# A change to a kernel

A Trainium2 kernel in Tile for eight cores. Each change is traced through the code before it is run; then its result is given, and at the end why.

## The inputs

From the reference program:

~~~python
kernel_name = 'mk_vit_tower_d1_tok_img768_r4_baa32f'
~~~

The reference program's inputs, by name, type and shape, before any split over the cores:

~~~text
x: bfloat16 [128, 3, 64, 64]
L0_tok_W: bfloat16 [192, 768]
L0_tok_b: bfloat16 [192]
L0_attn_W_attn: bfloat16 [192, 576]
L0_attn_b_attn: bfloat16 [576]
L0_attn_W_proj: bfloat16 [192, 192]
L0_attn_b_proj: bfloat16 [192]
L0_ffn_norm_scale: bfloat16 [192]
L0_ffn_gate_w: bfloat16 [16, 192]
L0_ffn_gate_b: bfloat16 [16]
L0_ffn_mlp1_w: bfloat16 [16, 768, 192]
L0_ffn_mlp1_b: bfloat16 [16, 768]
L0_ffn_mlp2_w: bfloat16 [16, 192, 384]
L0_ffn_mlp2_b: bfloat16 [16, 192]
~~~

## The kernel

This version passes the check below.

~~~python
import math
import numpy as np
import ml_dtypes
from concourse import mybir
ACT = mybir.ActivationFunctionType
ALU = mybir.AluOpType
F32 = mybir.dt.float32
BF = mybir.dt.bfloat16
AX = mybir.AxisListType
NH, HD, T, C, E = 12, 16, 16, 192, 16
EPS = 1e-5
ALPHA = 1.702
GLU_CAP = ALPHA * 7.0 / (1.0 + math.exp(-ALPHA * 7.0))
def input_shard_spec():
    ranks = ("core_a", "core_b", "hbm")
    return {
        "x": (ranks, None, None, None),
        "L0_ffn_mlp1_w": (ranks, None, None),
        "L0_ffn_mlp2_w": (ranks, None, None),
    }
def _bf16_constants():
    parts = {}
    parts["ident"] = np.eye(128, dtype=np.float32)
    sel = np.zeros((128, 128), np.float32)
    for p in range(128):
        sel[p, (p // 16) * 16:(p // 16) * 16 + 16] = 1.0
    parts["bd"] = sel
    qm = np.zeros((128, 96), np.float32)
    for p in range(96):
        qm[p, (p // 16) * 16:(p // 16) * 16 + 16] = 1.0
    parts["qm"] = qm
    cl = np.zeros((128, 96), np.float32)
    cr = np.zeros((128, 16), np.float32)
    for j in range(16):
        cl[j, j::16] = 1.0
        cr[j, j + 1:] = -1e30
    parts["cl"] = cl
    parts["cr"] = cr
    inv = 1.0 / 10000.0 ** (np.arange(0, HD, 2, dtype=np.float32) / HD)
    fr = np.arange(T, dtype=np.float32)[:, None] * inv[None, :]
    sin = np.repeat(np.sin(fr), 2, axis=-1)
    sin[:, 0::2] *= -1.0
    st = np.zeros((128, 2, 16), np.float32)
    for p in range(96):
        st[p, 0] = sin[:, p % 16] * 0.25
        st[p, 1] = sin[:, p % 16]
    parts["sin"] = st.reshape(128, 32)
    offs, cols, o = {}, [], 0
    for k, v in parts.items():
        offs[k] = (o, o + v.shape[1])
        o += v.shape[1]
        cols.append(v)
    return offs, np.concatenate(cols, axis=1).astype(ml_dtypes.bfloat16)
def _cos_table():
    inv = 1.0 / 10000.0 ** (np.arange(0, HD, 2, dtype=np.float32) / HD)
    fr = np.arange(T, dtype=np.float32)[:, None] * inv[None, :]
    cos = np.repeat(np.cos(fr), 2, axis=-1)
    ct = np.zeros((128, 2, 16), np.float32)
    for p in range(96):
        ct[p, 0] = cos[:, p % 16] * 0.25
        ct[p, 1] = cos[:, p % 16]
    return ct.reshape(128, 32).astype(np.float32)
def kernel(tc, ins, outs):
    nc = tc.nc
    out = outs[0]
    offs, cb = _bf16_constants()
    cb_d = nc.inline_tensor(cb, name="cb")
    cos_d = nc.inline_tensor(_cos_table(), name="costab")
    with (
        tc.sbuf_pool(name="const", bufs=1) as cp,
        tc.sbuf_pool(name="act", bufs=2) as ap,
        tc.sbuf_pool(name="moe", bufs=3) as mp,
        tc.psum_pool(name="pmm", bufs=4) as pm,
        tc.psum_pool(name="ptp", bufs=2) as pt,
        tc.psum_pool(name="pacc", bufs=1) as pa,
    ):
        x_sb = cp.tile([128, 3, 512], BF, name="x_sb")
        xd = ins["x"][:, :, :, :].rearrange("b c h w -> c b (h w)")
        for c in range(3):
            nc.sync.dma_start(out=x_sb[:, c, :], in_=xd[c].rearrange("b (y f) -> b y f", y=8))
        wk = cp.tile([96, 2, 768], BF, name="wk")
        nc.scalar.dma_start(out=wk[:], in_=ins["L0_tok_W"][:, :].rearrange("(k p) f -> p k f", p=96))
        cbt = cp.tile([128, cb.shape[1]], BF, name="cbt")
        nc.scalar.dma_start(out=cbt[:], in_=cb_d[:, :])
        K = {k: cbt[:, a:b] for k, (a, b) in offs.items()}
        ident = K["ident"]
        cos = cp.tile([128, 2, 16], F32, name="cos")
        nc.scalar.dma_start(out=cos[:], in_=cos_d[:, :].rearrange("p (a t) -> p a t", a=2))
        w1n = cp.tile([128, 2, 6, 192], BF, name="w1n")
        nc.sync.dma_start(out=w1n[:], in_=ins["L0_ffn_mlp1_w"][:, :, :].rearrange("j (t p) h -> p j t h", p=128))
        w2n = cp.tile([96, 2, 2, 384], BF, name="w2n")
        nc.sync.dma_start(out=w2n[:], in_=ins["L0_ffn_mlp2_w"][:, :, :].rearrange("j (k p) i -> p j k i", p=96))
        tokb = cp.tile([1, 192], BF, name="tokb")
        nc.scalar.dma_start(out=tokb[:], in_=ins["L0_tok_b"][:].rearrange("(a c) -> a c", a=1))
        wat = cp.tile([97, 2, 576], BF, name="wat")
        nc.scalar.dma_start(out=wat[0:96], in_=ins["L0_attn_W_attn"][:, :].rearrange("(k p) f -> p k f", p=96))
        nc.scalar.dma_start(out=wat[96:97, 1, :], in_=ins["L0_attn_b_attn"][:].rearrange("(a c) -> a c", a=1))
        wpr = cp.tile([97, 2, 192], BF, name="wpr")
        nc.scalar.dma_start(out=wpr[0:96], in_=ins["L0_attn_W_proj"][:, :].rearrange("(k p) f -> p k f", p=96))
        nc.scalar.dma_start(out=wpr[96:97, 1, :], in_=ins["L0_attn_b_proj"][:].rearrange("(a c) -> a c", a=1))
        gwn = cp.tile([16, 192], BF, name="gwn")
        nc.scalar.dma_start(out=gwn[:], in_=ins["L0_ffn_gate_w"][:, :])
        gT = cp.tile([97, 2, 16], BF, name="gT")
        nc.scalar.dma_start(out=gT[96:97, 1, :], in_=ins["L0_ffn_gate_b"][:].rearrange("(a c) -> a c", a=1))
        nsr = cp.tile([1, 192], BF, name="nsr")
        nc.scalar.dma_start(out=nsr[:], in_=ins["L0_ffn_norm_scale"][:].rearrange("(a c) -> a c", a=1))
        b1n = cp.tile([16, 384, 2], BF, name="b1n")
        nc.scalar.dma_start(out=b1n[:], in_=ins["L0_ffn_mlp1_b"][:, :].rearrange("e (i g) -> e i g", g=2))
        b2 = cp.tile([16, 192], BF, name="b2")
        nc.scalar.dma_start(out=b2[:], in_=ins["L0_ffn_mlp2_b"][:, :])
        ones = cp.tile([1, 128], BF, name="ones")
        nc.vector.memset(ones[:], 1.0)
        nhalf = cp.tile([128, 1], F32, name="nhalf")
        nc.vector.memset(nhalf[:], -0.5)
        xnT, yT, tT, vaug = [], [], [], []
        for u in range(2):
            for lst, nm in ((xnT, "xnT"), (yT, "yT"), (tT, "tT")):
                t_ = cp.tile([97, 2, 128], BF, name=f"{nm}{u}")
                nc.gpsimd.memset(t_[96:97, :, :], 1.0)
                lst.append(t_)
            v_ = cp.tile([128, NH, 17], BF, name=f"vaug{u}")
            nc.gpsimd.memset(v_[:, :, 16:17], 1.0)
            vaug.append(v_)
        pat = cp.tile([128, 6, 256], BF, name="pat")
        wkT = cp.tile([128, 6, 192], BF, name="wkT")
        xv = x_sb[:].rearrange("p c (r w q) -> p c w r q", r=8, w=4, q=16)
        xr = cp.tile([128, 3, 4, 128], BF, name="xr")
        for c in range(3):
            ro = xr[:, c].rearrange("p w (r q) -> p w r q", q=16)
            if c == 1:
                nc.scalar.copy(out=ro, in_=xv[:, c])
            else:
                nc.vector.tensor_copy(ro, xv[:, c])
            ps = pt.tile([128, 4, 128], BF, name="tp")
            for w in range(4):
                nc.tensor.transpose(ps[:, w, :], xr[:, c, w, :], ident)
            src = ps[:].rearrange("p w (b s) -> p s b w", s=2)
            dst = pat[:, 2 * c:2 * c + 2, :].rearrange("p s (b w) -> p s b w", w=4)
            if c == 1:
                nc.scalar.copy(out=dst, in_=src)
            else:
                nc.vector.tensor_copy(dst, src)
        wv = wk[:].rearrange("p k (s f c) -> p k s f c", s=2, c=3)
        for hf in range(2):
            ps = pm.tile([128, 3, 192], BF, name="mm")
            for m in range(3):
                c, s = divmod(3 * hf + m, 2)
                for k in range(2):
                    nc.tensor.transpose(ps[:, m, k * 96:(k + 1) * 96], wv[:, k, s, :, c], ident[0:96, 0:96])
            if hf == 0:
                nc.vector.tensor_copy(wkT[:, 3 * hf:3 * hf + 3, :], ps[:])
            else:
                nc.scalar.copy(out=wkT[:, 3 * hf:3 * hf + 3, :], in_=ps[:])
        acc = []
        for u in range(2):
            h = pa.tile([128, 192], F32, name=f"acc{u}")
            nc.tensor.matmul(h[:], ones[:], tokb[:], start=True, stop=False)
            for ch in range(6):
                nc.tensor.matmul(h[:], pat[:, ch, u * 128:(u + 1) * 128], wkT[:, ch, :], start=False, stop=(ch == 5))
            acc.append(h)
        wrot = cp.tile([97, 2, 384], BF, name="wrot")
        rv = wrot[:].rearrange("p k (i g) -> p k i g", g=2)
        av = wat[:, :, 0:384].rearrange("p k (i g) -> p k i g", g=2)
        for g in range(2):
            nc.gpsimd.tensor_copy(rv[0:96, :, :, g], av[0:96, :, :, 1 - g])
            nc.gpsimd.tensor_copy(rv[96:97, 1, :, g], av[96:97, 1, :, 1 - g])
        ps = pt.tile([96, 2, 16], BF, name="tp")
        for k in range(2):
            nc.tensor.transpose(ps[:, k, :], gwn[:, k * 96:(k + 1) * 96], ident[0:16, 0:16])
        nc.vector.tensor_copy(gT[0:96, :, :], ps[:])
        ps = pt.tile([96, 2], F32, name="tp")
        for k in range(2):
            nc.tensor.matmul(ps[:, k:k + 1], nsr[:, k * 96:(k + 1) * 96], ones[:, 0:1], start=True, stop=True)
        nsc = cp.tile([96, 2], F32, name="nsc")
        nc.vector.tensor_copy(nsc[:], ps[:])
        m1 = [cp.tile([96, 2, 768], BF, name=f"m1_{j}") for j in range(2)]
        m2 = [cp.tile([128, 3, 192], BF, name=f"m2_{j}") for j in range(2)]
        W1 = [cp.tile([97, 8, 2 * 768], BF, name=f"W1_{j}") for j in range(2)]
        W2 = [cp.tile([128, 8, 3 * 192], BF, name=f"W2_{j}") for j in range(2)]
        og = [cp.tile([128, 8, 192], BF, name=f"og{u}") for u in range(2)]
        b1v = b1n[:, :, 1]
        nc.vector.tensor_scalar(b1v, b1v, 1.0, None, op0=ALU.add)
        for j in range(2):
            nc.sync.dma_start(
                out=W1[j][96:97, :, 768:1536],
                in_=ins["L0_ffn_mlp1_b"][:, :].rearrange("(r j) c -> j r c", j=2)[j:j + 1],
            )
            vv = W1[j][96:97, :, 768:1536].rearrange("p r (i g) -> p r i g", g=2)[:, :, :, 1]
            nc.gpsimd.tensor_scalar(vv, vv, 1.0, 0.0, op0=ALU.add, op1=ALU.add)
        n_ev = 0
        for j in range(2):
            for k in range(2):
                ps = pm.tile([96, 768], BF, name="mm")
                for t in range(6):
                    nc.tensor.transpose(ps[:, t * 128:(t + 1) * 128], w1n[:, j, t, k * 96:(k + 1) * 96], ident)
                if k == 0:
                    nc.vector.tensor_copy(m1[j][:, k, :], ps[:])
                else:
                    nc.scalar.copy(out=m1[j][:, k, :], in_=ps[:])
            ps = pm.tile([128, 3, 192], BF, name="mm")
            for t in range(3):
                for k in range(2):
                    nc.tensor.transpose(ps[:, t, k * 96:(k + 1) * 96], w2n[:, j, k, t * 128:(t + 1) * 128], ident[0:96, 0:96])
            if j == 0:
                nc.scalar.copy(out=m2[j][:], in_=ps[:])
            else:
                nc.vector.tensor_copy(m2[j][:], ps[:])
        cc_cm = tc.collective(
            replica_groups=[list(range(8))],
            shared_outs=[W1[0][0:96], W2[0][:], W1[1][0:96], W2[1][:], og[0][:], og[1][:]],
            sems=6,
        )
        with cc_cm as cc:
            for j in range(2):
                inc = cc.remote_dma_broadcast_einops(
                    W1[j][0:96], m1[j][:].rearrange("p k c -> p (k c)"), remote_sem=cc.sems[2 * j], repeat="R p f -> S p R f")
                cc.wait_inc(cc.sems[2 * j], inc, acquire=[W1[j][0:96]])
                inc = cc.remote_dma_broadcast_einops(
                    W2[j][:], m2[j][:].rearrange("p t h -> p (t h)"), remote_sem=cc.sems[2 * j + 1], repeat="R p f -> S p R f")
                cc.wait_inc(cc.sems[2 * j + 1], inc, acquire=[W2[j][:]])
            def layer_stats(h, nm, post):
                st = ap.tile([128, 6], F32, name=f"st{nm}")
                nc.vector.bn_stats(st[:], h[:])
                mv = ap.tile([128, 2], F32, name=f"mv{nm}")
                nc.vector.bn_aggr(mv[:], st[:])
                return mv
            def rsq(src, mul, add, nm):
                ve = ap.tile([128, 1], F32, name=f"ve{nm}")
                nc.vector.tensor_scalar(ve[:], src, mul, add, op0=ALU.mult, op1=ALU.add)
                r = ap.tile([128, 1], F32, name=f"r{nm}")
                nc.gpsimd.tensor_tensor(r[:], ve[:], nhalf[:], op=ALU.pow)
                return r
            combT, xn2s = [], []
            combs = []
            for u in range(2):
                h = acc[u]
                mv = layer_stats(h, "a", None)
                rstd = rsq(mv[:, 1:2], 1.0, EPS, "a")
                xn = ap.tile([128, 192], BF, name="xn")
                nc.vector.tensor_scalar(xn[:], h[:], mv[:, 0:1], rstd[:], op0=ALU.subtract, op1=ALU.mult)
                ps = pt.tile([96, 2, 128], BF, name="tp")
                for k in range(2):
                    nc.tensor.transpose(ps[:, k, :], xn[:, k * 96:(k + 1) * 96], ident)
                nc.vector.tensor_copy(xnT[u][0:96], ps[:])
                X = xnT[u]
                rows = (96, 97)
                qk = pm.tile([96, 2, 2, 128], F32, name="mm")
                rt = pm.tile([96, 2, 2, 128], F32, name="mm")
                for dst, wsrc in ((rt, wrot), (qk, wat)):
                    for a in range(2):
                        for g in range(2):
                            o = a * 192 + g * 96
                            for k in range(2):
                                n = rows[k]
                                nc.tensor.matmul(dst[:, a, g, :], wsrc[0:n, k, o:o + 96], X[0:n, k, :], start=(k == 0), stop=(k == 1))
                vp = pm.tile([128, 192], F32, name="mm")
                for k in range(2):
                    n = rows[k]
                    nc.tensor.matmul(vp[:], X[0:n, k, :], wat[0:n, k, 384:576], start=(k == 0), stop=(k == 1))
                rb = ap.tile([96, 2, 2, 128], BF, name="rb")
                nc.scalar.copy(out=rb[:], in_=rt[:])
                qc = ap.tile([96, 2, 2, 128], BF, name="qc")
                g4 = lambda t_: t_.rearrange("p a g (b t) -> p a (g b) t", t=16)
                nc.vector.tensor_tensor(g4(qc[:]), g4(qk[:]), cos[0:96].unsqueeze(2).broadcast_to([96, 2, 16, 16]), op=ALU.mult)
                sin = K["sin"][0:96].rearrange("p (a t) -> p a t", a=2)
                nc.vector.tensor_tensor(g4(rb[:]), g4(rb[:]), sin.unsqueeze(2).broadcast_to([96, 2, 16, 16]), op=ALU.mult)
                nc.vector.tensor_tensor(qc[:], qc[:], rb[:], op=ALU.add)
                nc.scalar.copy(out=vaug[u][:, :, 0:16], in_=vp[:].rearrange("p (h d) -> p h d", d=16))
                qx = ap.tile([96, 16, 6, 16], BF, name="qx")
                nc.vector.tensor_tensor(
                    qx[:],
                    qc[:, 0].rearrange("p g (b t) -> p (g b) t", t=16).unsqueeze(2).broadcast_to([96, 16, 6, 16]),
                    K["qm"][0:96].rearrange("p (h t) -> p h t", t=16).unsqueeze(1).broadcast_to([96, 16, 6, 16]),
                    op=ALU.mult,
                )
                sc = pm.tile([96, 16, 16], F32, name="mm")
                nc.tensor.matmul(sc[:], K["cl"][0:16, :], K["cr"][0:16].unsqueeze(1).broadcast_to([16, 16, 16]), start=True, stop=False, skip_group_check=True)
                for g in range(2):
                    for b in range(8):
                        i = g * 8 + b
                        nc.tensor.matmul(
                            sc[:, i, :], qx[:, i].rearrange("p h t -> p (h t)"), qc[:, 1, g, b * 16:(b + 1) * 16],
                            start=False, stop=(i == 15), skip_group_check=True)
                mx = ap.tile([96, 16], F32, name="mx")
                nc.vector.tensor_reduce(mx[:], sc[:], axis=AX.X, op=ALU.max)
                sd = ap.tile([96, 16, 16], F32, name="sd")
                nc.vector.tensor_tensor(sd[:], sc[:], mx[:].unsqueeze(2).broadcast_to([96, 16, 16]), op=ALU.subtract)
                pr = ap.tile([96, 2, 128], BF, name="pr")
                nc.scalar.activation(pr[:].rearrange("p g c -> p (g c)"), sd[:].rearrange("p a b -> p (a b)"), ACT.Exp)
                pT = pt.tile([128, 2, 96], BF, name="tp")
                for g in range(2):
                    nc.tensor.transpose(pT[:, g, :], pr[:, g, :], ident[0:96, 0:96])
                pTs = ap.tile([128, 192], BF, name="pTs")
                nc.vector.tensor_copy(pTs[:], pT[:].rearrange("p g c -> p (g c)"))
                px = ap.tile([128, 12, 8, 16], BF, name="px")
                for lo, hi in ((0, 12),):
                    nc.vector.tensor_tensor(
                        px[:, lo:hi],
                        pTs[:].rearrange("p (h t) -> p h t", t=16)[:, lo:hi].unsqueeze(2).broadcast_to([128, hi - lo, 8, 16]),
                        K["bd"].rearrange("p (b t) -> p b t", t=16).unsqueeze(1).broadcast_to([128, hi - lo, 8, 16]),
                        op=ALU.mult,
                    )
                y = pm.tile([128, 12, 17], F32, name="mm")
                for hh in range(NH):
                    nc.tensor.matmul(y[:, hh, :], px[:, hh].rearrange("p b t -> p (b t)"), vaug[u][:, hh, :], start=True, stop=True)
                rs = ap.tile([128, 12, 1], F32, name="rs")
                nc.vector.reciprocal(rs[:], y[:, :, 16:17])
                yn = ap.tile([128, 12, 16], BF, name="yn")
                nc.vector.tensor_tensor(yn[:], y[:, :, 0:16], rs[:].broadcast_to([128, 12, 16]), op=ALU.mult)
                ps = pt.tile([96, 2, 128], BF, name="tp")
                for k in range(2):
                    nc.tensor.transpose(ps[:, k, :], yn[:].rearrange("p h d -> p (h d)")[:, k * 96:(k + 1) * 96], ident)
                nc.vector.tensor_copy(yT[u][0:96], ps[:])
                for k in range(2):
                    n = rows[k]
                    nc.tensor.matmul(h[:], yT[u][0:n, k, :], wpr[0:n, k, :], start=False, stop=(k == 1), skip_group_check=True)
                mv = layer_stats(h, "b", None)
                fac = rsq(mv[:, 1:2], 1.0 + EPS, EPS * EPS, "b")
                tn = ap.tile([128, 192], BF, name="tn")
                nc.vector.tensor_scalar(tn[:], h[:], mv[:, 0:1], fac[:], op0=ALU.subtract, op1=ALU.mult)
                ps = pt.tile([96, 2, 128], BF, name="tp")
                for k in range(2):
                    nc.tensor.transpose(ps[:, k, :], tn[:, k * 96:(k + 1) * 96], ident)
                nc.vector.tensor_tensor(tT[u][0:96], ps[:], nsc[:].unsqueeze(2).broadcast_to([96, 2, 128]), op=ALU.mult)
                gp = pt.tile([128, 16], F32, name="tp")
                for k in range(2):
                    n = rows[k]
                    nc.tensor.matmul(gp[:], tT[u][0:n, k, :], gT[0:n, k, :], start=(k == 0), stop=(k == 1))
                m8 = ap.tile([128, 8], F32, name="m8")
                nc.vector.max(m8[:], gp[:])
                nm = ap.tile([128, 1], F32, name="nm")
                nc.vector.tensor_scalar(nm[:], m8[:, 0:1], -1.0, None, op0=ALU.mult)
                eg = ap.tile([128, 16], F32, name="eg")
                nc.scalar.activation(eg[:], gp[:], ACT.Exp, bias=nm[:])
                em = ap.tile([128, 16], F32, name="em")
                es = ap.tile([128, 1], F32, name="es")
                nc.vector.scalar_tensor_tensor(em[:], gp[:], m8[:, 3:4], eg[:], op0=ALU.is_ge, op1=ALU.mult, accum_out=es[:])
                er = ap.tile([128, 1], F32, name="er")
                nc.vector.reciprocal(er[:], es[:])
                cb_ = ap.tile([128, 16], BF, name="comb")
                nc.vector.tensor_scalar(cb_[:], em[:], er[:], None, op0=ALU.mult)
                ps = pt.tile([16, 128], BF, name="tp")
                nc.tensor.transpose(ps[:], cb_[:], ident)
                ct = ap.tile([16, 128], BF, name="combT")
                nc.vector.tensor_copy(ct[:], ps[:])
                combT.append(ct)
                rstd2 = rsq(mv[:, 1:2], 1.0, EPS, "c")
                x2 = ap.tile([128, 192], F32, name="xn2")
                nc.vector.tensor_scalar(x2[:], h[:], mv[:, 0:1], rstd2[:], op0=ALU.subtract, op1=ALU.mult)
                xn2s.append(x2)
            order = [2 * r + j for j in range(2) for r in range(8)]
            for u in range(2):
                h = acc[u]
                nc.tensor.matmul(h[:], combT[u][:], b2[:], start=False, stop=False, skip_group_check=True)
                for n_, e in enumerate(order):
                    r, j = divmod(e, 2)
                    if n_ % 4 == 0:
                        bc = pt.tile([128, 4, 128], F32, name="tp")
                        for q in range(4):
                            nc.tensor.matmul(bc[:, q, :], ident[0:16, order[n_ + q]:order[n_ + q] + 1].broadcast_to([16, 128]), combT[u][:], start=True, stop=True)
                        bcs = mp.tile([128, 4, 128], BF, name="bcs")
                        nc.scalar.activation(bcs[:], bc[:], ACT.Copy, scale=1.0 / ALPHA)
                    w1e = W1[j][:, r, :].rearrange("p (k i g) -> p k g i", k=2, g=2)
                    gl = pm.tile([128, 3, 128], F32, name="mm")
                    ln = pm.tile([128, 3, 128], F32, name="mm")
                    for g, dst in ((0, gl), (1, ln)):
                        for t in range(3):
                            for k in range(2):
                                n = rows[k]
                                nc.tensor.matmul(dst[:, t, :], w1e[0:n, k, g, t * 128:(t + 1) * 128], tT[u][0:n, k, :], start=(k == 0), stop=(k == 1))
                    s_ = mp.tile([128, 3, 128], BF, name="s")
                    nc.scalar.activation(s_[:], gl[:], ACT.Silu, scale=ALPHA)
                    l_ = mp.tile([128, 3, 128], BF, name="l")
                    nc.vector.tensor_scalar(l_[:], ln[:], -6.0, 8.0, op0=ALU.max, op1=ALU.min)
                    l2 = mp.tile([128, 3, 128], BF, name="l2")
                    nc.gpsimd.tensor_tensor(l2[:], l_[:], bcs[:, n_ % 4].unsqueeze(1).broadcast_to([128, 3, 128]), op=ALU.mult)
                    s2 = mp.tile([128, 3, 128], BF, name="s2")
                    nc.vector.tensor_scalar(s2[:], s_[:], GLU_CAP, None, op0=ALU.min)
                    a_ = mp.tile([128, 3, 128], BF, name="a")
                    nc.vector.tensor_tensor(a_[:], s2[:], l2[:], op=ALU.mult)
                    w2e = W2[j][:, r, :].rearrange("p (t h) -> p t h", t=3)
                    for t in range(3):
                        nc.tensor.matmul(h[:], a_[:, t, :], w2e[:, t, :], start=False, stop=(t == 2 and n_ == 15), skip_group_check=True)
                ob = ap.tile([128, 192], BF, name="ob")
                nc.vector.tensor_tensor(ob[:], h[:], xn2s[u][:], op=ALU.add)
                inc = cc.remote_dma_broadcast_einops(og[u][:], ob[:], remote_sem=cc.sems[4 + u], repeat="R p f -> S p R f")
                cc.wait_inc(cc.sems[4 + u], inc, acquire=[og[u][:]])
                nc.sync.dma_start(
                    out=out[:, :, :].rearrange("(r u b) n c -> u (b n) r c", r=8, u=2)[u],
                    in_=og[u][:],
                )
~~~

## The check

Each version is built for the chip and then run in the instruction-level simulator with its race detector on. The run must end, and the outputs must be finite and agree with the reference within bounds. A version can fail by a data race, a semaphore race, a deadlock, NaN or inf, wrong values, a read of memory that it has not written, or a refusal by the build. The simulator fills memory that was never written with NaN and refuses most reads of bytes that still belong to an earlier tile. Tile gives a tile its slot at its first write; tiles of one tag take their slots in the order in which the code first writes them, while other ready work may be reordered; a deadlock over slots is found when the kernel is built.

## Change 1, to the kernel above

~~~diff
--- before.py
+++ after.py
@@ -50,7 +50,9 @@
         offs[k] = (o, o + v.shape[1])
         o += v.shape[1]
         cols.append(v)
-    return offs, np.concatenate(cols, axis=1).astype(ml_dtypes.bfloat16)
+    cos = _cos_table().view(np.uint16)
+    offs["cos"] = (o, o + cos.shape[1])
+    return offs, np.concatenate([np.concatenate(cols, axis=1).astype(ml_dtypes.bfloat16).view(np.uint16), cos], axis=1)
 def _cos_table():
     inv = 1.0 / 10000.0 ** (np.arange(0, HD, 2, dtype=np.float32) / HD)
     fr = np.arange(T, dtype=np.float32)[:, None] * inv[None, :]
@@ -65,7 +67,7 @@
     out = outs[0]
     offs, cb = _bf16_constants()
     cb_d = nc.inline_tensor(cb, name="cb")
-    cos_d = nc.inline_tensor(_cos_table(), name="costab")
+    one_d = nc.inline_tensor(np.tile(np.array([0.0, 1.0], np.float32), 8 * 384).reshape(1, 8, 768).astype(ml_dtypes.bfloat16), name="oned")
     with (
         tc.sbuf_pool(name="const", bufs=1) as cp,
         tc.sbuf_pool(name="act", bufs=2) as ap,
@@ -76,38 +78,45 @@
     ):
         x_sb = cp.tile([128, 3, 512], BF, name="x_sb")
         xd = ins["x"][:, :, :, :].rearrange("b c h w -> c b (h w)")
+        cbt = cp.tile([128, cb.shape[1]], mybir.dt.uint16, name="cbt")
+        nc.scalar.dma_start(out=cbt[:], in_=cb_d[:, :])
         for c in range(3):
             nc.sync.dma_start(out=x_sb[:, c, :], in_=xd[c].rearrange("b (y f) -> b y f", y=8))
         wk = cp.tile([96, 2, 768], BF, name="wk")
         nc.scalar.dma_start(out=wk[:], in_=ins["L0_tok_W"][:, :].rearrange("(k p) f -> p k f", p=96))
-        cbt = cp.tile([128, cb.shape[1]], BF, name="cbt")
-        nc.scalar.dma_start(out=cbt[:], in_=cb_d[:, :])
-        K = {k: cbt[:, a:b] for k, (a, b) in offs.items()}
+        K = {k: cbt[:, a:b].bitcast(F32 if k == "cos" else BF) for k, (a, b) in offs.items()}
         ident = K["ident"]
-        cos = cp.tile([128, 2, 16], F32, name="cos")
-        nc.scalar.dma_start(out=cos[:], in_=cos_d[:, :].rearrange("p (a t) -> p a t", a=2))
+        cos = K["cos"].rearrange("p (a t) -> p a t", a=2)
+        row = lambda name: ins[name][:].rearrange("(a c) -> a c", a=1)
+        tokb = cp.tile([1, 192], BF, name="tokb")
+        nc.scalar.dma_start(out=tokb[:], in_=row("L0_tok_b"))
         w1n = cp.tile([128, 2, 6, 192], BF, name="w1n")
-        nc.sync.dma_start(out=w1n[:], in_=ins["L0_ffn_mlp1_w"][:, :, :].rearrange("j (t p) h -> p j t h", p=128))
+        for j in range(2):
+            nc.sync.dma_start(out=w1n[:, j], in_=ins["L0_ffn_mlp1_w"][j].rearrange("(t p) h -> p t h", p=128))
         w2n = cp.tile([96, 2, 2, 384], BF, name="w2n")
         nc.sync.dma_start(out=w2n[:], in_=ins["L0_ffn_mlp2_w"][:, :, :].rearrange("j (k p) i -> p j k i", p=96))
-        tokb = cp.tile([1, 192], BF, name="tokb")
-        nc.scalar.dma_start(out=tokb[:], in_=ins["L0_tok_b"][:].rearrange("(a c) -> a c", a=1))
         wat = cp.tile([97, 2, 576], BF, name="wat")
         nc.scalar.dma_start(out=wat[0:96], in_=ins["L0_attn_W_attn"][:, :].rearrange("(k p) f -> p k f", p=96))
-        nc.scalar.dma_start(out=wat[96:97, 1, :], in_=ins["L0_attn_b_attn"][:].rearrange("(a c) -> a c", a=1))
+        nc.sync.dma_start(out=wat[96:97, 1, :], in_=row("L0_attn_b_attn"))
         wpr = cp.tile([97, 2, 192], BF, name="wpr")
-        nc.scalar.dma_start(out=wpr[0:96], in_=ins["L0_attn_W_proj"][:, :].rearrange("(k p) f -> p k f", p=96))
-        nc.scalar.dma_start(out=wpr[96:97, 1, :], in_=ins["L0_attn_b_proj"][:].rearrange("(a c) -> a c", a=1))
         gwn = cp.tile([16, 192], BF, name="gwn")
-        nc.scalar.dma_start(out=gwn[:], in_=ins["L0_ffn_gate_w"][:, :])
+        nc.sync.dma_start(out=gwn[:], in_=ins["L0_ffn_gate_w"][:, :])
+        nsr = cp.tile([1, 192], BF, name="nsr")
+        nc.sync.dma_start(out=nsr[:], in_=row("L0_ffn_norm_scale"))
         gT = cp.tile([97, 2, 16], BF, name="gT")
-        nc.scalar.dma_start(out=gT[96:97, 1, :], in_=ins["L0_ffn_gate_b"][:].rearrange("(a c) -> a c", a=1))
-        nsr = cp.tile([1, 192], BF, name="nsr")
-        nc.scalar.dma_start(out=nsr[:], in_=ins["L0_ffn_norm_scale"][:].rearrange("(a c) -> a c", a=1))
-        b1n = cp.tile([16, 384, 2], BF, name="b1n")
-        nc.scalar.dma_start(out=b1n[:], in_=ins["L0_ffn_mlp1_b"][:, :].rearrange("e (i g) -> e i g", g=2))
+        W1 = [cp.tile([97, 8, 2 * 768], BF, name=f"W1_{j}") for j in range(2)]
+        W2 = [cp.tile([128, 8, 3 * 192], BF, name=f"W2_{j}") for j in range(2)]
+        nc.sync.dma_start(out=wpr[0:96], in_=ins["L0_attn_W_proj"][:, :].rearrange("(k p) f -> p k f", p=96))
+        nc.sync.dma_start(out=wpr[96:97, 1, :], in_=row("L0_attn_b_proj"))
+        nc.sync.dma_start(out=gT[96:97, 1, :], in_=row("L0_ffn_gate_b"))
         b2 = cp.tile([16, 192], BF, name="b2")
-        nc.scalar.dma_start(out=b2[:], in_=ins["L0_ffn_mlp2_b"][:, :])
+        nc.sync.dma_start(out=b2[:], in_=ins["L0_ffn_mlp2_b"][:, :])
+        for j in range(2):
+            nc.sync.dma_start(
+                out=W1[j][96:97, :, 768:1536],
+                in_=ins["L0_ffn_mlp1_b"][:, :].rearrange("(r j) c -> j r c", j=2)[j:j + 1],
+            )
+            nc.sync.dma_start(out=W1[j][96:97, :, 0:768], in_=one_d[:, :, :])
         ones = cp.tile([1, 128], BF, name="ones")
         nc.vector.memset(ones[:], 1.0)
         nhalf = cp.tile([128, 1], F32, name="nhalf")
@@ -175,19 +184,7 @@
         nc.vector.tensor_copy(nsc[:], ps[:])
         m1 = [cp.tile([96, 2, 768], BF, name=f"m1_{j}") for j in range(2)]
         m2 = [cp.tile([128, 3, 192], BF, name=f"m2_{j}") for j in range(2)]
-        W1 = [cp.tile([97, 8, 2 * 768], BF, name=f"W1_{j}") for j in range(2)]
-        W2 = [cp.tile([128, 8, 3 * 192], BF, name=f"W2_{j}") for j in range(2)]
         og = [cp.tile([128, 8, 192], BF, name=f"og{u}") for u in range(2)]
-        b1v = b1n[:, :, 1]
-        nc.vector.tensor_scalar(b1v, b1v, 1.0, None, op0=ALU.add)
-        for j in range(2):
-            nc.sync.dma_start(
-                out=W1[j][96:97, :, 768:1536],
-                in_=ins["L0_ffn_mlp1_b"][:, :].rearrange("(r j) c -> j r c", j=2)[j:j + 1],
-            )
-            vv = W1[j][96:97, :, 768:1536].rearrange("p r (i g) -> p r i g", g=2)[:, :, :, 1]
-            nc.gpsimd.tensor_scalar(vv, vv, 1.0, 0.0, op0=ALU.add, op1=ALU.add)
-        n_ev = 0
         for j in range(2):
             for k in range(2):
                 ps = pm.tile([96, 768], BF, name="mm")
@@ -366,7 +363,7 @@
                     for g, dst in ((0, gl), (1, ln)):
                         for t in range(3):
                             for k in range(2):
-                                n = rows[k]
+                                n = 97
                                 nc.tensor.matmul(dst[:, t, :], w1e[0:n, k, g, t * 128:(t + 1) * 128], tT[u][0:n, k, :], start=(k == 0), stop=(k == 1))
                     s_ = mp.tile([128, 3, 128], BF, name="s")
                     nc.scalar.activation(s_[:], gl[:], ACT.Silu, scale=ALPHA)
~~~

### Trace

**1. Hunks in order.**
- `_bf16_constants`: returns a uint16 array, with the float32 cosine table appended as uint16 columns under key `"cos"`.
- `kernel` head: DRAM constant `costab` goes; `one_d`, bf16 `[1, 8, 768]`, comes.
- Loads: `cbt` becomes uint16 and is loaded first on the scalar queue. `K` holds bitcast slices, and the `cos` tile becomes a view. `row` is a new helper. `w1n` loads in two DMAs. Several loads move from scalar to sync. `b1n` goes. `W1` and `W2` are created earlier, and row 96 of `W1` gets a second DMA.
- Later: the old `W1`/`W2` creation, the `b1v` add, the bias DMA with its gpsimd add, and `n_ev` go.
- Expert loop: `n = rows[k]` becomes `n = 97` for both k.

No semaphore, PSUM tag or pool depth is named in the diff.

**2. Packed constants.** Widths before the new columns: ident 128, bd 128, qm 96, cl 96, cr 16, sin 32. The sum is 496, so `o` is 496 after the loop. `_cos_table()` gives `[128, 32]` float32, contiguous after `reshape` and `astype`. `.view(np.uint16)` doubles the last axis to 64. `offs["cos"]` is (496, 560). Both parts of the final concatenation are uint16 with 128 rows, so no value is converted and `cb.shape[1]` is 560. `_cos_table` is defined below its caller, but at module level, and it is looked up only when called. Name and widths agree.

**3. Is the float32 view aligned and the right size?** `cbt[:, 496:560].bitcast(F32)` starts at byte 992 of a row, which is 4 × 248. A row is 1120 bytes, or 280 float32 elements, so the row pitch also divides. The view is 32 float32 wide, and `rearrange("p (a t) -> p a t", a=2)` gives `[128, 2, 16]`, the old tile's shape. The Trainium skill's SBUF page requires an operand to start at a multiple of its element size; 992 satisfies that. The numpy view and the bitcast both keep byte order. The other slices are uint16 to bf16, equal in size, so offsets stand. The only writer is the DMA `out=cbt[:], in_=cb_d[:, :]`, uint16 to uint16. It casts nothing, so it may stay on the scalar queue; the skill's DMA page ties casting to GpSimd.

**4. Users of `K`.** `cos[0:96].unsqueeze(2).broadcast_to([96, 2, 16, 16])` now slices a view instead of a tile; `K["qm"][0:96]` is the same operation on the same kind of object. The multiply reads `qk` from PSUM and `cos` from SBUF, one PSUM input as before, in float32. Matmul and transpose operands `ident`, `K["cl"]` and `K["cr"]` arrive as bf16 because the bitcast selects BF for every key except `"cos"`. A transpose such as `nc.tensor.transpose(ps[:, w, :], xr[:, c, w, :], ident)` therefore still sees matching dtypes. Closed.

**5. Split `w1n` load.** `ins["L0_ffn_mlp1_w"][j]` drops the first axis of the per-core `[2, 768, 192]`, leaving `[768, 192]`. The rearrangement with p=128 gives `[128, 6, 192]`, and `w1n[:, j]` has that shape. Trips j=0 and j=1 write disjoint halves. The transposes read `w1n[:, j, t, ...]`, so each half has its writer. The only soft point is the bare integer index on an input. `xd[c]` does this on a view; whether `ins[...]` itself is such a view is not printed.

**6. Moved loads.** For each moved tile, writer and reader:
- `tokb`: scalar DMA before the `acc` matmul.
- `wat`: rows 0:96 on scalar and row 96 on sync, on disjoint partitions.
- `wpr`, `gwn`, `nsr`, `gT`, `b2`: the same destinations and sources, now on sync.

Could the mix of two queues leave `wat` half loaded when it is read? The skill gives no completion order between DMAs, but the readers, the `wrot` copies and the matmuls, depend on both writes by access, and Tile generates the waits for each. No manual semaphore counts these loads. `row("L0_attn_b_attn")` expands to the same `ins[name][:].rearrange("(a c) -> a c", a=1)`.

**7. Row 96 of `W1`.** The first DMA writes `W1[j][96:97, :, 768:1536]`, which is k=1. Its source `"(r j) c -> j r c"` with j=2, cut to `[j:j+1]`, is `[1, 8, 768]`: experts j, 2+j, ..., 14+j. The second writes columns 0:768, which is k=0, from `one_d`. `np.tile` of two values 8 × 384 times gives 6144 elements, which is 8 × 768, so the reshape holds. Both are bf16. The column ranges are disjoint, so completion order does not matter.

**8. Does n = 97 at k=0 read unwritten bytes?** `tT[u][0:97, 0, :]` includes row 96. The line `nc.gpsimd.memset(t_[96:97, :, :], 1.0)` fills both k. `W1[j][96, r, 0:768]` is filled by step 7 for all eight r. With 16 experts in `order`, (r, j) runs (0,0), (1,0), ..., (7,1), all inside the written range. Rows 0:96 arrive by broadcast, waited on with `acquire=[W1[j][0:96]]`.

**9. Is the arithmetic the same?** `w1e` is `"p (k i g) -> p k g i"`, g innermost. The `one_d` row is 0, 1, 0, 1, ..., so it is 0 for g=0 and 1 for g=1.
- `gl` at k=0 gains 1 × 0 = 0, and at k=1 gains the raw even-column bias.
- `ln` at k=0 gains 1 × 1 = 1, and at k=1 the raw odd-column bias.

The old code put bias + 1 on odd columns at k=1, rounded to bf16. The new sum is bias + 1, added in float32 in PSUM, slightly closer to exact. The clamp from -6.0 to 8.0 still matches the shifted value. The gpsimd add is removed, so no double add remains. The start and stop flags are unchanged, and 97 is a legal contraction length for the same operands as k=1.

**10. Does the collective clash with the row DMAs?** `shared_outs` names `W1[j][0:96]`; row 96 is outside it and is written only locally. Remote writes from other cores land in partitions 0 to 95. So an early or late remote broadcast cannot overwrite row 96. The row DMAs come before `tc.collective` in the code, and the matmuls that read row 96 come after it as ordinary Tile accesses. `cc.sems` keeps 6 entries and every increment and wait is untouched.

**11. Slots and removed names.** `W1` and `W2` are in `cp`, each with its own name as tag and one allocation, so an earlier first write displaces nothing. `b1n` and the `cos` tile go, while `cbt` grows by 128 bytes per partition; the total shrinks. `b1n`, `b1v`, `n_ev` and `cos_d` have no remaining reader. `rows` is still defined and used in the attention matmuls. PSUM tiles and their order of first writes are as they were.

**12. Weighing.** No fault was found. The riskiest new access is the k=0 read of row 96 of `W1` and `tT`. It closes on `out=W1[j][96:97, :, 0:768], in_=one_d[:, :, :]` together with the two-k memset of `t_[96:97, :, :]`. The float32 bitcast is second, closed by byte 992 and the 1120-byte row. What is left is builder acceptance of the uint16 inline tensor, the size-changing bitcast and the bare index `[j]`. The forecast is a pass.

Verdict before the run: it passes the check (chance of passing: 90 in 100).

### Result

The version passed the check.

## Why change 1 passed

A near version produced NaN or inf:

~~~text
concourse.bass_interp.WorkerFailure: Worker process crashed during simulation: 1 (exit code 1), 3 (exit code 1), 4 (exit code 1), 5 (exit code 1), 6 (exit code 1), 7 (exit code 1), 8 (exit code 1)
Worker 1 raised bass_rust.NonfiniteError: cb has 408 nan elements, 0.5691964285714285%
(The other workers' errors are in this exception's `raised`, and on stderr.)
~~~

From that version to this one:

~~~diff
--- before.py
+++ after.py
@@ -51,7 +51,7 @@
         o += v.shape[1]
         cols.append(v)
-    cos = _cos_table().view(ml_dtypes.bfloat16)
+    cos = _cos_table().view(np.uint16)
     offs["cos"] = (o, o + cos.shape[1])
-    return offs, np.concatenate([np.concatenate(cols, axis=1).astype(ml_dtypes.bfloat16), cos], axis=1)
+    return offs, np.concatenate([np.concatenate(cols, axis=1).astype(ml_dtypes.bfloat16).view(np.uint16), cos], axis=1)
 def _cos_table():
     inv = 1.0 / 10000.0 ** (np.arange(0, HD, 2, dtype=np.float32) / HD)
@@ -79,5 +79,5 @@
         x_sb = cp.tile([128, 3, 512], BF, name="x_sb")
         xd = ins["x"][:, :, :, :].rearrange("b c h w -> c b (h w)")
-        cbt = cp.tile([128, cb.shape[1]], BF, name="cbt")
+        cbt = cp.tile([128, cb.shape[1]], mybir.dt.uint16, name="cbt")
         nc.scalar.dma_start(out=cbt[:], in_=cb_d[:, :])
         for c in range(3):
@@ -85,7 +85,7 @@
         wk = cp.tile([96, 2, 768], BF, name="wk")
         nc.scalar.dma_start(out=wk[:], in_=ins["L0_tok_W"][:, :].rearrange("(k p) f -> p k f", p=96))
-        K = {k: cbt[:, a:b] for k, (a, b) in offs.items()}
+        K = {k: cbt[:, a:b].bitcast(F32 if k == "cos" else BF) for k, (a, b) in offs.items()}
         ident = K["ident"]
-        cos = K["cos"].bitcast(F32).rearrange("p (a t) -> p a t", a=2)
+        cos = K["cos"].rearrange("p (a t) -> p a t", a=2)
         row = lambda name: ins[name][:].rearrange("(a c) -> a c", a=1)
         tokb = cp.tile([1, 192], BF, name="tokb")
~~~

The place most easily broken is the packing of a float32 table beside bf16 constants. `_cos_table()` is sound as float32, but a float32 low half read as bf16 can have all exponent bits set and a nonzero mantissa, which is a NaN pattern. High halves cannot, since the cosines are finite.

The near version did this with `_cos_table().view(ml_dtypes.bfloat16)` and a BF `cbt`. Its message, `cb has 408 nan elements`, counts over 128 × 560 = 71,680 elements: 408/71,680 is the printed 0.569 %. The name `cb` is the inline tensor's. The 408 also divides by the six copies of the 16 table columns, 68 each, and by the two scalings, 34.

The passing lines type the packed data as `np.uint16` and `mybir.dt.uint16`, where no bit pattern is a NaN. `bitcast(F32 if k == "cos" else BF)` restores each dtype at the reader: the cosine bytes start at 992, a multiple of 4, and are only ever read whole. The message reports NaN elements in `cb`; that this DMA's read of the same bytes as uint16 raises no such error is read from the pass. Whether the bytes would have worked on a chip is not run.

The other risk, `n = 97` at k=0, is held by the `one_d` DMA into `W1[j][96:97, :, 0:768]` and by the memset of row 96 of `tT` over both k.

The trace in hindsight. The forecast was right. Steps 2, 3, 8 and 9 carry it: the 496 and 560 columns, byte 992, and row 96 written for both k with 0 and 1 against the bias all recount correctly. The gap is in step 3: it shows that uint16 to uint16 casts nothing and keeps bytes, but never asks what the low halves would be as bf16, which is what the near version died of; step 12 ranks the bitcast second for alignment alone. Steps 5 and 12 left three doubts as builder guesses: the bare `[j]` index, the uint16 inline tensor and the size-changing bitcast. The pass settles all three for this build.

To carry over. When float32 data is packed into a tensor of narrower elements, check what the half-words mean in the carrier's dtype: here a bf16 carrier showed NaNs to the simulator, and a uint16 carrier bitcast at the reader did not.
